# A change to a kernel

A Trainium2 kernel in Tile. Each change is traced through the code before it is run; then its result is given, and at the end why.

## The inputs

From the reference program:

~~~python
kernel_name = 'mk_adj_preln_d1_adj_768_a9e594'
def setup_inputs(seed: int = 0):
    np.random.seed(seed)
    _w = jnp.asarray
    def _rec_inputs():
        import jax
        import jax.numpy as jnp
        _gk = jax.random.key(seed)
        x = -0.0004039 + 1 * jax.random.normal(jax.random.fold_in(_gk, 1), (128, 64, 768), jnp.float32)
        _a = jax.random.bernoulli(jax.random.fold_in(_gk, 2), 0.0625, (128, 64, 64))
        _a = jnp.logical_or(_a, jnp.swapaxes(_a, -1, -2))
        _a = jnp.logical_or(_a, jnp.eye(64, dtype=bool))
        _af = _a.astype(jnp.float32)
        adj = _af
        return x, adj
    x, adj = _rec_inputs()
    def _L0_gnn_setup():
        import jax, jax.numpy as jnp
        import numpy as np
        B, S, H, L = (32, 512, 768, 2)
        def _layer_norm(z, a, b, eps=0.001):
            mu = jnp.mean(z, axis=-1, keepdims=True)
            sigma = jnp.std(z, axis=-1, keepdims=True, ddof=1)
            return (z - mu) / (sigma + eps) * a + b
        key = jax.random.key(seed)
        ks = jax.random.split(key, 6)
        hidden_state = jax.random.normal(ks[0], (B, S, H), dtype=jnp.float32)
        adjacency_matrix = (jax.random.uniform(ks[1], (B, S, S)) < 0.2).astype(jnp.float32)
        W_left = 0.05 * jax.random.normal(ks[2], (L, H, H), dtype=jnp.float32)
        W_right = 0.05 * jax.random.normal(ks[3], (L, H, H), dtype=jnp.float32)
        W_lin = 0.05 * jax.random.normal(ks[4], (L, H, H), dtype=jnp.float32)
        b_lin = jnp.zeros((L, H), dtype=jnp.float32)
        ln_a = jnp.ones((L, H), dtype=jnp.float32)
        ln_b = jnp.zeros((L, H), dtype=jnp.float32)
        return {'hidden_state': hidden_state, 'adjacency_matrix': adjacency_matrix, 'W_left': W_left, 'W_right': W_right, 'W_lin': W_lin, 'b_lin': b_lin, 'ln_a': ln_a, 'ln_b': ln_b}
    _L0_gnn_all = _L0_gnn_setup()
    _L0_gnn_in = {k: v for k, v in _L0_gnn_all.items() if k in ('W_left', 'W_right', 'W_lin', 'b_lin', 'ln_a', 'ln_b', )}
    del _L0_gnn_all
    return {
        "x": x,
        "adj": adj,
        "L0_gnn_W_left": _L0_gnn_in["W_left"],
        "L0_gnn_W_right": _L0_gnn_in["W_right"],
        "L0_gnn_W_lin": _L0_gnn_in["W_lin"],
        "L0_gnn_b_lin": _L0_gnn_in["b_lin"],
        "L0_gnn_ln_a": _L0_gnn_in["ln_a"],
        "L0_gnn_ln_b": _L0_gnn_in["ln_b"],
    }
~~~

## The kernel

This version passes the check below. Parts that the changes do not touch are left out, as marked.

~~~python
import math
from collections import deque
from contextlib import ExitStack
import concourse.bass as bass
import concourse.tile as tile
from concourse import mybir
from concourse._compat import with_exitstack
from concourse.masks import make_identity
F32 = mybir.dt.float32
I32 = mybir.dt.int32
AF = mybir.ActivationFunctionType
ALU = mybir.AluOpType
@with_exitstack
def kernel_body(
    ctx: ExitStack,
    tc: tile.TileContext,
    x: bass.AP,
    adj2: bass.AP,
    w_left: bass.AP,
    w_right: bass.AP,
    w_lin: bass.AP,
    b_lin: bass.AP,
# ... lines 23 to 25 left out
):
    nc = tc.nc
    B, S, H = x.shape
    L = w_lin.shape[0]
    P = 128
    C = H // P
    HH = H // 2
    K2 = 2
    D = K2 * P
    PAIR = P // S
    Q = 4
    T = Q * P
    TH = T // 2
    NB = B * S // T
    assert L == 2 and PAIR == 2 and C == 3 * K2 and TH == D
    EPS_IN, EPS_LN, EPS_ATT = 1e-5, 1e-3, 1e-10
    ISTEMPER = 1.0 / math.sqrt(H)
    const = ctx.enter_context(tc.tile_pool(name="const", bufs=1))
    wpool = ctx.enter_context(tc.tile_pool(name="weights", bufs=1))
    big = ctx.enter_context(tc.tile_pool(name="big", bufs=2))
    stat = ctx.enter_context(tc.tile_pool(name="stat", bufs=4))
    dram = ctx.enter_context(tc.tile_pool(name="dram", bufs=1, space=bass.MemoryType.DRAM))
    ps_st = ctx.enter_context(tc.tile_pool(name="ps_st", bufs=1, space=bass.MemoryType.PSUM))
    ps_aux = ctx.enter_context(tc.tile_pool(name="ps_aux", bufs=2, space=bass.MemoryType.PSUM))
    ctx.enter_context(tc.manual_schedule())
    NBB = T // S
# ... lines 52 to 54 left out
    none = [None]
    def put(slot, *fs):
        plan.setdefault(slot, []).extend(fs)
    def put_all(slot, fs, step=1):
        for f in fs:
            if f is not None:
                put(slot, f)
            slot += step
        return slot
    def run(slot):
        if slot in plan:
            for f in plan.pop(slot):
                f()
        elif idle:
            f = idle.popleft()
            if f is not None:
                f()
    SRC = {"l": w_left, "r": w_right, "n": w_lin}
    RAW = {8: (0, 1), 12: (1, 1), 9: (2, 1), 13: (2, 0), 3: (0, 2), 10: (1, 2), 11: (0, 0), 6: (1, 0), 14: (2, 2)}
    W_SUMS = ((5, "+", 8, 12), (9, "+", 9, 8), (8, "+", 8, 13), (0, "+", 5, 13), (4, "+", 3, 10),
# ... lines 75 to 77 left out
    T_SUMS = (("ta", "+", "B0", "B2"), ("u1", "-", "B3", "B2"), ("u2", "-", "u1", "B0"), ("u0", "-", "B5", "B4"),
              ("u3", "-", "B1", "u0"), ("td", "+", "B3", "B4"), ("tb", "-", "B5", "B1"), ("te", "-", "B0", "u3"),
              ("tc", "+", "B1", "u2"), ("tg", "+", "B2", "B4"), ("tf", "+", "B3", "B5"))
    ORDER = ((5, "X", "ta", "+2"), (8, "Z", "u1", "-0+2"), (0, "X", "u2", "+3"), (1, "Y", "u3", "-3"),
# ... lines 82 to 84 left out
    FIRST = {0: ("X", 5), 1: ("Z", 8), 3: ("Y", 1), 5: ("V", 6), 9: ("V", 7), 12: ("V", 13)}
    W = {}
    def paced(to, f):
        nc.vector.memset(to, 0.0)
        f()
    def load_w(l, kind):
        v = SRC[kind][l].rearrange("(c p) o -> p c o", p=P)
        t = W[l, kind] = [wpool.tile([P, K2, D], F32, name=f"w_{kind}_{s}") for s in range(len(ORDER))]
        def load(s, i, j):
            nc.sync.dma_start(t[s], v[:, j * K2:(j + 1) * K2, i * D:(i + 1) * D])
        if (l, kind) in ((0, "l"), (0, "r")):
            return [lambda s=s, ij=ij: load(s, *ij) for s, ij in RAW.items()]
        return [lambda s=s, ij=ij: paced(t[s][:, 0, :1], lambda: load(s, *ij)) for s, ij in RAW.items()]
    def centre(l):
        t = W[l, "n"]
        for j in range(3):
            blocks = [s for s, (_, jj) in RAW.items() if jj == j]
            m = stat.tile([P, 3, K2], F32, name="wm", bufs=2)
            mean = stat.tile([P, K2], F32, name="wmm", bufs=2)
            def mean_of(m=m, mean=mean):
                nc.vector.reduce_sum(mean, m.rearrange("p n c -> p c n"), axis=mybir.AxisListType.X)
                nc.vector.tensor_scalar_mul(mean, mean, 1.0 / H)
# ... lines 107 to 114 left out
    def added(eng, o, sign, a, b):
        (eng.tensor_add if sign == "+" else eng.tensor_sub)(o, a, b)
    def sums_w(l, kind, eng):
        t = W[l, kind]
        return [lambda o=o, s=s, a=a, b=b: added(eng, t[o], s, t[a], t[b]) for o, s, a, b in W_SUMS]
    def later(fs, apart):
        for f in fs:
            idle.extend(none * apart)
            idle.append(f)
    HT, TS = {}, {}
    cols = []
    def tokens_of(key):
        ht = HT[key]
        r = {f"B{2 * j + t}": ht[:, j * K2:(j + 1) * K2, t * TH:(t + 1) * TH] for j in range(3) for t in range(2)}
        r.update(TS.get(key, {}))
        return r
    def sums_t(key, eng=nc.gpsimd):
        ts = TS[key] = {}
        def one(o, s, m, n):
            t = big.tile([P, K2, TH], F32, name="ts", bufs=13)
            b = tokens_of(key)
            added(eng, t, s, b[m], b[n])
            ts[o] = t
        return [lambda x=x: one(*x) for x in T_SUMS]
    def put_sums_t(key, first, step, base):
        fs = sums_t(key)
        put_all(first, fs[:5], step)
        for f, s in zip(fs[5:], (21, 22, 23, 24, 25, 27)):
            put(max(base + s, first + 5 * step), f)
    def read(p, to, i, seen):
        what = ORDER[i][3]
        for n in range(0, len(what), 2):
            sign, o = what[n], int(what[n + 1])
            if o not in seen:
                seen.add(o)
                nc.scalar.activation(to(o), p, AF.Copy, scale=1.0 if sign == "+" else -1.0)
            else:
                added(nc.vector, to(o), sign, to(o), p)
    def column(name, src):
        t = const.tile([P, C], F32, name=name)
        nc.sync.dma_start(t, src.rearrange("(c p) -> p c", p=P))
        return t
    KEPT = [[dram.tile([P, C, T], F32, name=f"h{l}_{u}") for u in range(NB)] for l in range(L)]
    ROWS = [dram.tile([NBB, S, H], F32, name=f"z_{u}") for u in range(NB)]
    ATT = [[dram.tile([P, Q, S], F32, name=f"att{l}_{u}") for u in range(NB)] for l in range(L)]
    ident = const.tile([P, P], F32, name="ident")
    make_identity(nc, ident)
    eps_in = const.tile([P, 1], F32, name="eps_in")
    nc.gpsimd.memset(eps_in, EPS_IN)
    floor = const.tile([P, 1], F32, name="floor")
    nc.gpsimd.memset(floor, 1e-30)
    diff = const.tile([P, S], I32, name="diff")
    tri = const.tile([P, 2, S], F32, name="tri")
    for h in range(PAIR):
        r = slice(h * S, (h + 1) * S)
        nc.gpsimd.iota(diff[r], pattern=[[-1, S]], base=0, channel_multiplier=1)
    nc.vector.tensor_scalar(tri[:, 0, :], diff, 0.0, None, op0=ALU.is_le)
    nc.vector.tensor_scalar(tri[:, 1, :], diff, 0.0, None, op0=ALU.is_gt)
    def mean_var(mv, halves):
        st = stat.tile([P, 2, 6], F32, name="st")
        for n in range(2):
            nc.vector.bn_stats(st[:, n, :], halves[n])
        nc.vector.bn_aggr(mv, st)
    XR, KEEP = {}, {}
    START = (0, 2, 1, 3)
    def load_rows(l, u, pool):
        XR[l, u] = []
        if (l, u) == (0, 0):
            rows = x.rearrange("(n k h) s f -> n k (h s) f", k=Q, h=PAIR)
            for g in range(2):
                t = pool.tile([P, 2, H], F32, name="x", bufs=2)
                XR[l, u].extend([t[:, 0, :], t[:, 1, :]])
            for q in START:
                nc.sync.dma_start(XR[l, u][q], rows[0, q])
            return
        for g in range(2):
            t = pool.tile([P, 2, H], F32, name="x", bufs=2)
            for a in range(4):
                i = 4 * g + a
                src = x[u * NBB + i] if l == 0 else ROWS[u][i]
                nc.sync.dma_start(t[a * 32:(a + 1) * 32], src.rearrange("(k j) h -> j k h", k=2))
            XR[l, u].extend([t[:, 0, :], t[:, 1, :]])
    def load_h(which, l, u):
        ht = HT[which, l, u] = big.tile([P, C, T], F32, name="ht")
        nc.sync.dma_start(ht, KEPT[l][u])
    def affine(which, l, u, step=1):
        def part(c0):
            for c in range(c0, c0 + step):
                ht = HT[which, l, u][:, c, :]
                nc.scalar.activation(ht, ht, AF.Relu, bias=cols[1][:, c:c + 1], scale=cols[0][:, c:c + 1])
        return [lambda c=c: part(c) for c in range(0, C if l else 0, step)]
    def transpose_rows(l, u, pool):
        key, xr, todo = (1, l, u), XR[l, u], []
        if l == 0:
            mv = stat.tile([P, Q, 2], F32, name="mv0", bufs=2)
            sd = stat.tile([P, Q], F32, name="sd0", bufs=2)
            rs = stat.tile([P, Q], F32, name="rs0", bufs=2)
            nb = stat.tile([P, Q], F32, name="nb0", bufs=2)
            def scale(q0, q1):
                def deviation():
                    nc.scalar.activation(sd[:, q0:q1], mv[:, q0:q1, 1], AF.Sqrt, bias=eps_in)
                def inverse():
                    nc.vector.reciprocal(rs[:, q0:q1], sd[:, q0:q1])
                    nc.vector.scalar_tensor_tensor(nb[:, q0:q1], mv[:, q0:q1, 0], -1.0, rs[:, q0:q1],
                                                   op0=ALU.mult, op1=ALU.mult)
                return deviation, inverse
            def norm(q):
                nc.scalar.activation(xr[q], xr[q], AF.Relu, bias=nb[:, q:q + 1], scale=rs[:, q:q + 1])
            stats = [lambda q=q: mean_var(mv[:, q, :], [xr[q][:, :HH], xr[q][:, HH:]]) for q in range(Q)]
            norms = [lambda q=q: norm(q) for q in range(Q)]
            if u == 1:
                xb = pool.tile([P, H // 32, Q, 32], F32, name="xb", bufs=1)
                total, ss = (stat.tile([P, Q], F32, name=n, bufs=1) for n in ("total", "ss0"))
                def sums(q, to, **how):
                    nc.scalar.activation(xb[:, :, q, :], xr[q].rearrange("p (b j) -> p b j", j=32),
                                         accum_out=to[:, q:q + 1], **how)
                def inverse():
                    nc.scalar.activation(sd, ss, AF.Sqrt, bias=eps_in, scale=1.0 / H)
                    nc.vector.reciprocal(rs, sd)
                    nc.vector.tensor_mul(nb, total, rs)
                todo.extend([lambda q=q: sums(q, total, func=AF.Copy) for q in range(Q)])
                todo.append(lambda: nc.scalar.mul(total, total, -1.0 / H))
                todo.extend([lambda q=q: sums(q, ss, func=AF.Square, bias=total[:, q:q + 1]) for q in range(Q)])
                todo.extend([inverse, None] + norms)
            elif u:
                for f in stats + [lambda: [f() for f in scale(0, Q)]] + norms:
                    todo.extend([f, None])
            else:
                KEEP["nb"] = nb
                dev, inv = zip(*(scale(q, q + 1) for q in range(Q)))
                todo.extend([stats[START[0]], dev[START[0]]])
                for q, after in zip(START, START[1:] + (None,)):
                    if after is not None:
                        todo.append(stats[after])
                    todo.append(inv[q])
                    if after is not None:
                        todo.append(dev[after])
                    todo.append(norms[q])
        if (l, u) == (0, 0):
            ht = HT[key] = big.tile([P, C, T], F32, name="ht")
            def turn(n, q):
                if n < 2:
                    p = ps_aux.tile([P, 2, T], F32, name="aux")
                    banks = [p[:, 0], p[:, 1]]
                else:
                    banks = [ps_st.tile([P, 2 * TH], F32, name=m) for m in ("XY", "ZV")[n - 2]]
                for m, p in enumerate(banks):
                    for c in range(3):
                        nc.tensor.transpose(p[:, c * P:(c + 1) * P],
                                            xr[q][:, (3 * m + c) * P:(3 * m + c + 1) * P], ident)
                for m, p in enumerate(banks):
                    to = ht[:, 3 * m:3 * m + 3].rearrange("p c (a g s) -> p g c a s", a=4, g=2)
                    to = to[:, q // 2, :, q % 2 * 2:q % 2 * 2 + 2, :]
                    (nc.vector.tensor_copy if n < 2 else nc.scalar.copy)(
                        to, p[:, :3 * P].rearrange("p (c a s) -> p c a s", c=3, a=2))
            for n, q in enumerate(START):
                todo.append(lambda n=n, q=q: turn(n, q))
            todo.append(lambda: nc.sync.dma_start(KEPT[l][u], ht))
            return todo
        if (l, u) != (0, 1):
            xb = pool.tile([P, H // 32, Q, 32], F32, name="xb", bufs=1)
        def store():
            to = KEPT[l][u].rearrange("(b i) c t -> i c b t", b=4)
            for a in range(4):
                nc.sync.dma_start(to[:, :, :, a * P:(a + 1) * P],
                                  xb[a * 32:(a + 1) * 32].rearrange("i (c b) q j -> i c b (q j)", b=4))
        for q in range(Q):
            todo.append(lambda q=q: nc.vector.transpose(
                xb[:, :, q, :], xr[q].rearrange("p (b j) -> p b j", j=32)))
            todo.extend(none * ((l, u) != (0, 1)))
        todo.append(store)
        return todo
    def places(pool, shapes, names):
        for n in names:
            shape, bufs = shapes[n]
            pool.tile(shape, F32, name=n, bufs=bufs)
    def pass_one(l, aside):
        with tc.tile_pool(name=f"one{l}", bufs=2, reuse_waits="tile") as sp:
            ADJ, CHAIN, M = {}, {}, {}
# ... lines 294 to 296 left out
            def load_adj(u):
                ADJ[u] = sp.tile([P, Q, 2, S], F32, name="adj")
                for h in range(PAIR):
                    nc.sync.dma_start(ADJ[u][h * S:(h + 1) * S].rearrange("p s k i -> p s (k i)"), adj_t[u, h])
            def softmax(u):
                return [lambda: next(CHAIN[u], None)] * 8
            def prepare(u):
                todo = transpose_rows(l, u, sp)
                todo.append(lambda: load_h(1, l, u))
                if u + 1 < NB:
                    todo.append(lambda: load_rows(l, u + 1, sp))
                todo.extend(softmax(u - 2) if u > 1 else [])
                todo.append(lambda: load_adj(u))
                todo.extend(none * ((9 if u > 1 else 15) if l else 0))
                return todo + affine(1, l, u)
            def project(u, k, just):
# ... lines 313 to 316 left out
                for i, (at, t, _) in ((i, (o[1], o[2], o[3])) for i, o in enumerate(ORDER)):
                    new = i in FIRST
                    if new:
                        bank[at] = ps_st.tile([P, 2 * TH], F32, name=at)
# ... lines 321 to 328 left out
                    if i == 0 and k == 0:
                        if u:
                            scores(u - 1)
                        M[u] = sp.tile([P, C, NBB, 2, S], F32, name="m", bufs=1)
# ... lines 333 to 337 left out
            def scores(u):
                ht, m, adj = HT[1, l, u], M[u], ADJ[u]
                p = ps_aux.tile([P, 2, T], F32, name="aux")[:, 0].rearrange("p (q m) -> p q m", q=Q)
# ... lines 341 to 349 left out
                def chain():
                    wm = sp.tile([P, Q, 2, S], F32, name="wm", bufs=1)
                    for k in range(2):
                        nc.gpsimd.tensor_tensor(wm[:, :, k], adj[:, :, 1 - k],
                                                tri[:, k].unsqueeze(1).to_broadcast([P, Q, S]), op=ALU.mult)
                    yield
                    flat = wm.rearrange("p q k j -> p (q k j)")
                    for i in range(0, P, 32):
                        r = wm.rearrange("p q k j -> p q (k j)")[i:i + 32, :, i % S:i % S + 95]
                        nc.vector.tensor_tensor(r, p[i:i + 32, :, i % S:i % S + 95], r, op=ALU.mult)
                        if i % S:
                            yield
                    v = adj[:, :, 0, :]
                    nc.vector.tensor_add(v, wm[:, :, 0], wm[:, :, 1])
                    yield
                    nc.scalar.activation(v, v, AF.Exp, scale=ISTEMPER)
                    yield
                    nc.vector.tensor_mul(v, v, adj[:, :, 1, :])
                    s = stat.tile([P, Q], F32, name="s", bufs=2)
                    nc.vector.reduce_sum(s, v, axis=mybir.AxisListType.X)
                    yield
                    nc.vector.tensor_scalar_add(s, s, EPS_ATT)
                    nc.vector.reciprocal(s, s)
                    nc.vector.tensor_tensor(v, v, s.unsqueeze(2).to_broadcast([P, Q, S]), op=ALU.mult)
                    yield
                    at = flat[:, :Q * S].rearrange("p (g q i) -> p g q i", g=2, q=Q)
                    nc.vector.transpose(at.rearrange("p g q i -> p q g i"),
                                        v.rearrange("p q (g j) -> p q g j", g=2))
                    to = ATT[l][u].rearrange("(b g j) q (h i) -> b h g j q i", b=2, g=2, h=2)
                    for a in range(4):
                        for g in range(2):
                            nc.sync.dma_start(to[a // 2, a % 2, g], at[a * 32:(a + 1) * 32, g])
                CHAIN[u] = chain()
            just = {}
            if l == 0:
                load_rows(0, 0, sp)
                warm = stat.tile([P, 1], F32, name="warm", bufs=1)
                nc.scalar.activation(warm, eps_in, AF.Sqrt)
                nc.sync.dma_start(dram.tile([1, 8], F32, name="first"), XR[0, 0][START[0]][:1, :8])
                for f in load_w(0, "l") + load_w(0, "r"):
                    f()
                todo = transpose_rows(0, 0, sp)
                for f in todo[:-1]:
                    f()
                load_rows(0, 1, sp)
                todo[-1]()
                def hold(of):
                    t = stat.tile([P, 1], F32, name="hold", bufs=1)
                    nc.gpsimd.tensor_copy(t, of)
                ws, vs = sums_w(0, "l", nc.gpsimd), sums_w(0, "l", nc.vector)
                hold(KEEP["nb"][:, START[-1]:START[-1] + 1])
                for f in ws[:2]:
                    f()
                t, w = deque(sums_t((1, 0, 0), nc.vector)), deque(vs[2:])
                needs = ("t", "wt", "wt", "ttwww", "wwww", "w", "tw", "t", "ww", "ww", "", "t", "t", "t", "t")
                for i, what in enumerate(needs):
                    for f in [(t if c == "t" else w).popleft() for c in what]:
                        if i < 3:
                            f()
                        else:
                            just.setdefault(i - 3, []).append(f)
                assert not t and not w
            load_adj(0)
            if l == 0:
                cols.extend([column("a_col", ln_a[0]), column("b_col", ln_b[0])])
            else:
                load_rows(l, 1, sp)
                warm = stat.tile([P, 1], F32, name="warm", bufs=1)
# ... lines 418 to 451 left out
    rows = {}
    def row(name, src, n0, n1, to):
        rows[name] = to
        nc.sync.dma_start(to, bass.AP(tensor=src.tensor, offset=src.offset + n0, ap=[[0, P], [1, n1 - n0]]))
    def bias(l):
        t = big.tile([P, 4, D], F32, name="bias", bufs=1)
        later([lambda i=i, to=to: paced(t[:, to, :1], lambda: row(f"b{i}", b_lin[l], i * D, (i + 1) * D, t[:, to]))
               for i, to in enumerate((1, 2, 0))], 3)
        bm = stat.tile([P, 3], F32, name="bm", bufs=1)
        bs = stat.tile([P, 1], F32, name="bs", bufs=1)
        def mean():
            nc.vector.reduce_sum(bm, t[:, :3], axis=mybir.AxisListType.X)
            nc.vector.reduce_sum(bs, bm, axis=mybir.AxisListType.X)
        def centred():
            nc.vector.tensor_scalar_mul(bs, bs, -1.0 / H)
            nc.vector.tensor_scalar_add(t[:, :3], t[:, :3], bs)
        def combined():
            nc.vector.tensor_add(t[:, 1], t[:, 1], t[:, 0])
            nc.vector.tensor_add(t[:, 3], t[:, 1], t[:, 2])
        def negated(n):
            nc.vector.tensor_scalar_mul(t[:, n], t[:, n], -1.0)
        later([mean, centred, combined, lambda: negated(0), lambda: negated(2)], 3)
        return t
    AHEAD = []
    PRELOAD = {0: 0, 3: 1, 5: 2, 9: 3}
    def fresh(l, i, rs):
        bank = ps_st.tile([P, 2 * TH], F32, name=FIRST[i][0])
        b = bank.rearrange("p (r d) -> p r d", r=2)[:, :len(rs)]
        if i in PRELOAD:
            nc.scalar.copy(b, rows["bias", l][:, PRELOAD[i]].unsqueeze(1).to_broadcast([P, len(rs), D]))
        return b
    def pass_two(l, aside):
        last = l == L - 1
        with tc.tile_pool(name=f"two{l}", bufs=2, reuse_waits="tile") as sp:
            if last:
                for name, src in (("a", ln_a), ("b", ln_b)):
                    row(name, src[l], 0, H, sp.tile([P, H], F32, name=name, bufs=1))
            else:
                places(sp, {"hl": ([P, Q, H], 2), "at": ([P, Q, S], 3), "x": ([P, 2, H], 2),
                            "xb": ([P, H // 32, Q, 32], 1), "z": ([P, H], 3)}, ("hl", "at", "x", "xb", "z"))
            AT, HL = {}, {}
            def load(u):
                if (2, l, u) not in HT:
                    load_h(2, l, u)
                AT[u] = sp.tile([P, Q, S], F32, name="at", bufs=3)
                nc.sync.dma_start(AT[u], ATT[l][u])
            def context(u, r):
                hl, at = HL[u], AT[u]
                lo, hi = slice(0, S), slice(S, P)
                cx = [ps_aux.tile([P, 2, T], F32, name="aux") for _ in range(2)]
                for n in range(2):
                    for (j, k, i) in ((lo, 0, lo), (hi, 0, hi), (lo, 1, hi), (hi, 1, lo)):
                        q = r + 2 * k
                        m = n if j == lo else 1 - n
                        nc.tensor.matmul(cx[k][i, m, :HH], at[j, q, :], hl[j, q, m * HH:(m + 1) * HH],
                                         start=True, stop=True)
                return [c[:, :, :HH] for c in cx]
            def batch(r, k, h):
                return 4 * (h if k == 0 else 1 - h) + r + 2 * k
            XS = {}
            def last_block(u):
                rest = big.tile([P, C, T], F32, name="ht").rearrange("p c t -> p (c t)")
                rows["-b"] = sp.tile([P, H], F32, name="nb", bufs=1)
                for r in range(2):
                    XS[u, r] = [rest[:, n * H:(n + 1) * H] for n in (2 * r, 2 * r + 1)]
                def load(r):
                    for k in range(2):
                        for h in range(PAIR):
                            nc.sync.dma_start(XS[u, r][k][h * S:(h + 1) * S], x[u * NBB + batch(r, k, h)])
                put(1, lambda: load(1))
                put(6, lambda: nc.gpsimd.tensor_scalar_mul(rows["-b"], rows["b"], -1.0))
                put(20, lambda: load(0))
                for xs, slot in zip(XS[u, 1], (22, 40)):
                    put(slot, lambda xs=xs: nc.gpsimd.tensor_add(xs, xs, rows["b"]))
            def finish_last(u, r):
                cx = context(u, r)
                zs = [sp.tile([P, H], F32, name="z", bufs=4) for _ in range(2)]
                squares = sp.tile([P, Q, H], F32, name="hl", bufs=2)
                two = "p (n d) -> p n d"
                xs = XS[u, r]
                ss = [stat.tile([P, 1], F32, name="ss_e", bufs=2) for _ in range(2)]
                rs = [stat.tile([P, 1], F32, name="sd_e", bufs=2) for _ in range(2)]
                for k in (1, 0):
                    nc.scalar.activation(squares[:, k].rearrange(two, n=2), cx[k], AF.Square, accum_out=ss[k])
                    nc.vector.tensor_tensor(zs[1 - k].rearrange(two, n=2), cx[1 - k],
                                            rows["a"].rearrange(two, n=2), op=ALU.mult)
                    nc.scalar.activation(rs[k], ss[k], AF.Sqrt, bias=floor, scale=1.0 / (H - 1.0))
                for k in (1, 0):
                    nc.vector.tensor_scalar_add(rs[k], rs[k], EPS_LN)
                    nc.vector.reciprocal(rs[k], rs[k])
                    nc.vector.scalar_tensor_tensor(zs[k], zs[k], rs[k], rows["-b"], op0=ALU.mult, op1=ALU.max)
                    nc.vector.tensor_add(xs[k], xs[k], zs[k])
                    for h, queue in enumerate((nc.sync, nc.scalar)):
                        queue.dma_start(out[u * NBB + batch(r, k, h)], xs[k][h * S:(h + 1) * S])
                return []
            def residual(u, r):
                XS[u, r] = [sp.tile([P, H], F32, name="xr", bufs=4) for _ in range(2)]
                for k in range(2):
                    for h in range(PAIR):
                        nc.sync.dma_start(XS[u, r][k][h * S:(h + 1) * S], x[u * NBB + batch(r, k, h)])
            def finish(u, r):
                cx = context(u, r)
                zs = [sp.tile([P, H], F32, name="z", bufs=4 if last else 3) for _ in range(2)]
                if last and not u and not r:
                    residual(u, r)
                two = "p (n d) -> p n d"
                ss = stat.tile([P, 2], F32, name="ss")
                sd = stat.tile([P, 2], F32, name="sd1")
                rs = stat.tile([P, 2], F32, name="rs1")
                for k in range(2):
                    nc.scalar.activation(zs[k].rearrange(two, n=2), cx[k], AF.Square, accum_out=ss[:, k:k + 1])
                nc.scalar.activation(sd, ss, AF.Sqrt, bias=floor, scale=1.0 / (H - 1.0))
                def inverse():
                    nc.vector.tensor_scalar_add(rs, sd, EPS_LN)
                    nc.vector.reciprocal(rs, rs)
                def scaled(k):
                    if last:
                        nc.vector.scalar_tensor_tensor(
                            zs[k].rearrange(two, n=2), cx[k], rs[:, k:k + 1],
                            rows["a"].rearrange(two, n=2), op0=ALU.mult, op1=ALU.mult)
                        nc.gpsimd.tensor_add(zs[k], zs[k], rows["b"])
                        return
                    if (u, r, k) == (NB - 1, 1, 1):
                        nc.vector.tensor_scalar_mul(zs[k].rearrange(two, n=2), cx[k], rs[:, k:k + 1])
                    else:
                        nc.scalar.activation(zs[k].rearrange(two, n=2), cx[k], AF.Copy, scale=rs[:, k:k + 1])
                    for h in range(PAIR):
                        nc.sync.dma_start(ROWS[u][batch(r, k, h)], zs[k][h * S:(h + 1) * S])
                def done(k):
                    if last:
                        xs = XS[u, r]
                        nc.vector.scalar_tensor_tensor(xs[k], zs[k], 0.0, xs[k], op0=ALU.max, op1=ALU.add)
                        for h in range(PAIR):
                            nc.sync.dma_start(out[u * NBB + batch(r, k, h)], xs[k][h * S:(h + 1) * S])
                        if k and u + r < NB - 1:
                            residual(u + r, 1 - r)
                return [inverse] + [lambda k=k: scaled(k) for k in range(2)] + [lambda k=k: done(k) for k in range(2)]
            def linear(u, rs, base, ends, more):
                b, w = tokens_of((2, l, u)), W[l, "n"]
                if rs[0] == 0:
                    HL[u] = sp.tile([P, Q, H], F32, name="hl", bufs=2)
                hl, seen = HL[u], set()
                bank = {"X": AHEAD.pop()}
                early = {0: 3, 2: 5, 6: 9}
                for i, (s, at, t, _) in enumerate(ORDER):
                    if i in FIRST and i not in PRELOAD:
                        bank[at] = fresh(l, i, rs)
                    p = bank[at]
                    for n, r in enumerate(rs):
                        for c in range(K2):
                            nc.tensor.matmul(p[:, n], b[t][:, c, r * P:(r + 1) * P], w[s][:, c, :],
                                             start=(i in FIRST and i not in PRELOAD and n == c == 0),
                                             stop=(c == K2 - 1), skip_group_check=True)
                        if n == 0:
                            run(base + 2 * i)
                    read(p, lambda o: hl[:, o % 2 * 2 + rs[0]:o % 2 * 2 + rs[0] + len(rs), o // 2 * D:(o // 2 + 1) * D],
                         i, seen)
                    if i in early:
                        bank[FIRST[early[i]][0]] = fresh(l, early[i], rs)
                    if i == 11 and more:
                        AHEAD.append(fresh(l, 0, more))
                    if i in ends:
                        what, slots = ends[i]
                        for f, n in zip(finish(*what), slots):
                            put(n, f)
                    run(base + 2 * i + 1)
            load(0)
            for u in range(NB):
                turn = not last and u >= NB - 2
                if u + 1 < NB:
                    load(u + 1)
                    put_all(9 if u else 15, affine(2, l, u + 1))
                    put_sums_t((2, l, u + 1), 15 if u else 21, 1, 0)
                    if turn:
                        load_rows(1, 0, sp)
                        put_all(10, transpose_rows(1, 0, sp), 2)
                    if u in aside:
                        aside[u]()
                    ends = {}
                    if u:
                        ends = {0: ((u - 1, 0), (6, 7, 8, 11, 12)), 7: ((u - 1, 1), (20, 21, 22, 30, 30))}
                    linear(u, (0, 1), 0, ends, (0, 1) if u + 2 < NB else (0,))
                    for n in sorted(plan):
                        plan[n - 30] = plan.pop(n)
                else:
                    if turn:
                        load_h(1, 1, 0)
                        put_all(28, affine(1, 1, 0), 3)
                        put_sums_t((1, 1, 0), 38, 2, 30)
                        ends = ({0: ((u - 1, 0), (12, 13, 15, 19, 21)), 11: ((u - 1, 1), (34, 35, 36, 42, 44))},
                                {4: ((u, 0), (50, 51, 52, 56, 58))})
                    else:
                        last_block(u)
                        ends = ({0: ((u - 1, 0), (12, 13, 15, 19, 21)), 9: ((u - 1, 1), (28, 29, 30, 39, 41))},
                                {2: ((u, 0), (44, 48, 51, 61, 62))})
                    linear(u, (0,), 0, ends[0], (1,))
                    linear(u, (1,), 30, ends[1], ())
                    for n in sorted(plan):
                        run(n)
                    for f in (finish_last if last else finish)(u, 1):
                        f()
    def one_aside(l):
        def begin():
            later(load_w(l, "n"), 1)
            centre(l)
            later(sums_w(l, "n", nc.gpsimd), 3)
            rows["bias", l] = bias(l)
        return begin
    def two_aside(kind):
        def begin():
            later(load_w(1, kind), 1)
            later(sums_w(1, kind, nc.gpsimd), 3)
        return begin
    pass_one(0, {1: one_aside(0)})
    pass_two(0, {1: two_aside("l"), 2: two_aside("r")})
    pass_one(1, {1: one_aside(1)})
    pass_two(1, {})
def kernel(x, adj, L0_gnn_W_left, L0_gnn_W_right, L0_gnn_W_lin, L0_gnn_b_lin, L0_gnn_ln_a, L0_gnn_ln_b):
# ... lines 670 to 685 left out
    for name, a in given.items():
        arrays[f"in_{name}_dram"] = a = np.ascontiguousarray(a)
        args.append(nc.dram_tensor(f"in_{name}_dram", a.shape, mybir.dt.from_np(a.dtype), kind="ExternalInput").ap())
    args.append(nc.dram_tensor("out_0_dram", x.shape, F32, kind="ExternalOutput").ap())
# ... lines 690 to 694 left out
~~~

## The check

Each version is built for the chip and then run in the instruction-level simulator with its race detector on. The run must end, and the outputs must be finite and agree with the reference within bounds. A version can fail by a data race, a semaphore race, a deadlock, NaN or inf, wrong values, a read of memory that it has not written, or a refusal by the build. The simulator fills memory that was never written with NaN and refuses most reads of bytes that still belong to an earlier tile. Tile gives a tile its slot at its first write; tiles of one tag take their slots in the order in which the code first writes them, while other ready work may be reordered; a deadlock over slots is found when the kernel is built.

## Change 1, to the kernel above

~~~diff
--- before.py
+++ after.py
@@ -157,25 +157,27 @@
     KEPT = [[dram.tile([P, C, T], F32, name=f"h{l}_{u}") for u in range(NB)] for l in range(L)]
     ROWS = [dram.tile([NBB, S, H], F32, name=f"z_{u}") for u in range(NB)]
     ATT = [[dram.tile([P, Q, S], F32, name=f"att{l}_{u}") for u in range(NB)] for l in range(L)]
-    ident = const.tile([P, P], F32, name="ident")
-    make_identity(nc, ident)
     eps_in = const.tile([P, 1], F32, name="eps_in")
     nc.gpsimd.memset(eps_in, EPS_IN)
     floor = const.tile([P, 1], F32, name="floor")
     nc.gpsimd.memset(floor, 1e-30)
-    diff = const.tile([P, S], I32, name="diff")
     tri = const.tile([P, 2, S], F32, name="tri")
-    for h in range(PAIR):
-        r = slice(h * S, (h + 1) * S)
-        nc.gpsimd.iota(diff[r], pattern=[[-1, S]], base=0, channel_multiplier=1)
-    nc.vector.tensor_scalar(tri[:, 0, :], diff, 0.0, None, op0=ALU.is_le)
-    nc.vector.tensor_scalar(tri[:, 1, :], diff, 0.0, None, op0=ALU.is_gt)
+    KEEP = {}
+    def constants(pool):
+        KEEP["ident"] = pool.tile([P, P], F32, name="ident", bufs=1)
+        make_identity(nc, KEEP["ident"])
+        diff = pool.tile([P, S], I32, name="diff", bufs=1)
+        for h in range(PAIR):
+            r = slice(h * S, (h + 1) * S)
+            nc.gpsimd.iota(diff[r], pattern=[[-1, S]], base=0, channel_multiplier=1)
+        nc.vector.tensor_scalar(tri[:, 0, :], diff, 0.0, None, op0=ALU.is_le)
+        nc.vector.tensor_scalar(tri[:, 1, :], diff, 0.0, None, op0=ALU.is_gt)
     def mean_var(mv, halves):
-        st = stat.tile([P, 2, 6], F32, name="st")
+        st = stat.tile([P, 2, 6], F32, name="st", bufs=2)
         for n in range(2):
             nc.vector.bn_stats(st[:, n, :], halves[n])
         nc.vector.bn_aggr(mv, st)
-    XR, KEEP = {}, {}
+    XR = {}
     START = (0, 2, 1, 3)
     def load_rows(l, u, pool):
         XR[l, u] = []
@@ -261,7 +263,7 @@
                 for m, p in enumerate(banks):
                     for c in range(3):
                         nc.tensor.transpose(p[:, c * P:(c + 1) * P],
-                                            xr[q][:, (3 * m + c) * P:(3 * m + c + 1) * P], ident)
+                                            xr[q][:, (3 * m + c) * P:(3 * m + c + 1) * P], KEEP["ident"])
                 for m, p in enumerate(banks):
                     to = ht[:, 3 * m:3 * m + 3].rearrange("p c (a g s) -> p g c a s", a=4, g=2)
                     to = to[:, q // 2, :, q % 2 * 2:q % 2 * 2 + 2, :]
@@ -382,6 +384,7 @@
                 CHAIN[u] = chain()
             just = {}
             if l == 0:
+                constants(sp)
                 load_rows(0, 0, sp)
                 warm = stat.tile([P, 1], F32, name="warm", bufs=1)
                 nc.scalar.activation(warm, eps_in, AF.Sqrt)
@@ -487,13 +490,11 @@
                 for name, src in (("a", ln_a), ("b", ln_b)):
                     row(name, src[l], 0, H, sp.tile([P, H], F32, name=name, bufs=1))
             else:
-                places(sp, {"hl": ([P, Q, H], 2), "at": ([P, Q, S], 3), "x": ([P, 2, H], 2),
-                            "xb": ([P, H // 32, Q, 32], 1), "z": ([P, H], 3)}, ("hl", "at", "x", "xb", "z"))
+                places(sp, {"hl": ([P, Q, H], 2), "at": ([P, Q, S], 2), "x": ([P, 2, H], 2),
+                            "xb": ([P, H // 32, Q, 32], 1), "z": ([P, H], 4)}, ("hl", "at", "x", "xb", "z"))
             AT, HL = {}, {}
-            def load(u):
-                if (2, l, u) not in HT:
-                    load_h(2, l, u)
-                AT[u] = sp.tile([P, Q, S], F32, name="at", bufs=3)
+            def load_at(u):
+                AT[u] = sp.tile([P, Q, S], F32, name="at", bufs=2)
                 nc.sync.dma_start(AT[u], ATT[l][u])
             def context(u, r):
                 hl, at = HL[u], AT[u]
@@ -506,6 +507,24 @@
                         nc.tensor.matmul(cx[k][i, m, :HH], at[j, q, :], hl[j, q, m * HH:(m + 1) * HH],
                                          start=True, stop=True)
                 return [c[:, :, :HH] for c in cx]
+            def context_block(u):
+                hl, at = HL[u], AT[u]
+                lo, hi = slice(0, S), slice(S, P)
+                aux = [ps_aux.tile([P, 2, T], F32, name="aux") for _ in range(2)]
+                x, y = (ps_st.tile([P, 2 * TH], F32, name=n) for n in "XY")
+                wide = {(1, 0): y, (1, 1): x, (0, 0): aux[0][:, 0], (0, 1): aux[0][:, 1]}
+                parts = {}
+                for r in (1, 0):
+                    for k in range(2):
+                        parts[r, k] = [wide[r, k], aux[1][:, r, k * D:(k + 1) * D]]
+                    rows_at = ((lo, 0, lo), (hi, 0, hi), (lo, 1, hi), (hi, 1, lo))
+                    first = [(j, k, i, int(j == hi)) for j, k, i in rows_at]
+                    then = [(j, k, i, int(j == lo)) for j, k, i in rows_at[1::2] + rows_at[::2]]
+                    for j, k, i, n in first + then:
+                        q = r + 2 * k
+                        nc.tensor.matmul(parts[r, k][n][i], at[j, q, :], hl[j, q, n * T:T + n * D],
+                                         start=True, stop=True)
+                return parts
             def batch(r, k, h):
                 return 4 * (h if k == 0 else 1 - h) + r + 2 * k
             XS = {}
@@ -529,8 +548,8 @@
                 squares = sp.tile([P, Q, H], F32, name="hl", bufs=2)
                 two = "p (n d) -> p n d"
                 xs = XS[u, r]
-                ss = [stat.tile([P, 1], F32, name="ss_e", bufs=2) for _ in range(2)]
-                rs = [stat.tile([P, 1], F32, name="sd_e", bufs=2) for _ in range(2)]
+                of = stat.tile([P, 2, 2], F32, name="of", bufs=1)
+                ss, rs = ([of[:, n, k:k + 1] for k in range(2)] for n in range(2))
                 for k in (1, 0):
                     nc.scalar.activation(squares[:, k].rearrange(two, n=2), cx[k], AF.Square, accum_out=ss[k])
                     nc.vector.tensor_tensor(zs[1 - k].rearrange(two, n=2), cx[1 - k],
@@ -549,15 +568,66 @@
                 for k in range(2):
                     for h in range(PAIR):
                         nc.sync.dma_start(XS[u, r][k][h * S:(h + 1) * S], x[u * NBB + batch(r, k, h)])
+            def finish_block(u, more):
+                parts = context_block(u)
+                tiles = ((0, 0), (0, 1), (1, 0), (1, 1))
+                zs = {t: sp.tile([P, H], F32, name="z", bufs=4) for t in tiles}
+                cut = (slice(0, T), slice(T, H))
+                for t in ((1, 1), (1, 0)):
+                    nc.vector.tensor_copy(zs[t][:, cut[0]], parts[t][0])
+                    parts[t][0] = zs[t][:, cut[0]]
+                    if t == (1, 1):
+                        AHEAD.append(fresh(l, 0, more))
+                ss = stat.tile([P, Q, 2], F32, name="ssb", bufs=2)
+                sd = stat.tile([P, Q], F32, name="sdb", bufs=2)
+                rs = stat.tile([P, Q], F32, name="rsb", bufs=2)
+                def squares(t):
+                    junk = zs[0, t[1]]
+                    for n in range(2):
+                        nc.scalar.activation(junk[:, cut[n]], parts[t][n], AF.Square,
+                                             accum_out=ss[:, 2 * t[0] + t[1], n:n + 1])
+                def deviation():
+                    nc.vector.reduce_sum(sd, ss, axis=mybir.AxisListType.X)
+                    nc.scalar.activation(sd, sd, AF.Sqrt, bias=floor, scale=1.0 / (H - 1.0))
+                def inverse():
+                    nc.vector.tensor_scalar_add(rs, sd, EPS_LN)
+                    nc.vector.reciprocal(rs, rs)
+                def scaled(t):
+                    by = rs[:, 2 * t[0] + t[1]:2 * t[0] + t[1] + 1]
+                    for n in range(2):
+                        to = zs[t][:, cut[n]]
+                        if last:
+                            nc.vector.scalar_tensor_tensor(to, parts[t][n], by, rows["a"][:, cut[n]],
+                                                           op0=ALU.mult, op1=ALU.mult)
+                        else:
+                            nc.scalar.activation(to, parts[t][n], AF.Copy, scale=by)
+                    if last:
+                        nc.gpsimd.tensor_add(zs[t], zs[t], rows["b"])
+                    else:
+                        kept(u, *t, zs[t])
+                order = ((1, 1), (1, 0), (0, 0), (0, 1))
+                put_each = lambda slots, f: [put(n, lambda t=t: f(t)) for n, t in zip(slots, order)]
+                put_each((25, 26, 28, 29), squares)
+                put(30, deviation)
+                put(32, inverse)
+                put_each((33, 34, 35, 36), scaled)
+                if last:
+                    put_each((37, 39, 41, 43), lambda t: added_to(u, *t, zs[t]))
+            def kept(u, r, k, z):
+                for h in range(PAIR):
+                    nc.sync.dma_start(ROWS[u][batch(r, k, h)], z[h * S:(h + 1) * S])
+            def added_to(u, r, k, z):
+                xs = XS[u, r][k]
+                nc.vector.scalar_tensor_tensor(xs, z, 0.0, xs, op0=ALU.max, op1=ALU.add)
+                for h in range(PAIR):
+                    nc.sync.dma_start(out[u * NBB + batch(r, k, h)], xs[h * S:(h + 1) * S])
             def finish(u, r):
                 cx = context(u, r)
-                zs = [sp.tile([P, H], F32, name="z", bufs=4 if last else 3) for _ in range(2)]
-                if last and not u and not r:
-                    residual(u, r)
+                zs = [sp.tile([P, H], F32, name="z", bufs=4) for _ in range(2)]
                 two = "p (n d) -> p n d"
-                ss = stat.tile([P, 2], F32, name="ss")
-                sd = stat.tile([P, 2], F32, name="sd1")
-                rs = stat.tile([P, 2], F32, name="rs1")
+                ss = stat.tile([P, 2], F32, name="ss", bufs=2)
+                sd = stat.tile([P, 2], F32, name="sd1", bufs=2)
+                rs = stat.tile([P, 2], F32, name="rs1", bufs=2)
                 for k in range(2):
                     nc.scalar.activation(zs[k].rearrange(two, n=2), cx[k], AF.Square, accum_out=ss[:, k:k + 1])
                 nc.scalar.activation(sd, ss, AF.Sqrt, bias=floor, scale=1.0 / (H - 1.0))
@@ -575,16 +645,10 @@
                         nc.vector.tensor_scalar_mul(zs[k].rearrange(two, n=2), cx[k], rs[:, k:k + 1])
                     else:
                         nc.scalar.activation(zs[k].rearrange(two, n=2), cx[k], AF.Copy, scale=rs[:, k:k + 1])
-                    for h in range(PAIR):
-                        nc.sync.dma_start(ROWS[u][batch(r, k, h)], zs[k][h * S:(h + 1) * S])
+                    kept(u, r, k, zs[k])
                 def done(k):
                     if last:
-                        xs = XS[u, r]
-                        nc.vector.scalar_tensor_tensor(xs[k], zs[k], 0.0, xs[k], op0=ALU.max, op1=ALU.add)
-                        for h in range(PAIR):
-                            nc.sync.dma_start(out[u * NBB + batch(r, k, h)], xs[k][h * S:(h + 1) * S])
-                        if k and u + r < NB - 1:
-                            residual(u + r, 1 - r)
+                        added_to(u, r, k, zs[k])
                 return [inverse] + [lambda k=k: scaled(k) for k in range(2)] + [lambda k=k: done(k) for k in range(2)]
             def linear(u, rs, base, ends, more):
                 b, w = tokens_of((2, l, u)), W[l, "n"]
@@ -608,18 +672,23 @@
                          i, seen)
                     if i in early:
                         bank[FIRST[early[i]][0]] = fresh(l, early[i], rs)
-                    if i == 11 and more:
+                    if i == 11 and more and 12 not in ends:
                         AHEAD.append(fresh(l, 0, more))
                     if i in ends:
                         what, slots = ends[i]
-                        for f, n in zip(finish(*what), slots):
-                            put(n, f)
+                        if slots:
+                            for f, n in zip(finish(*what), slots):
+                                put(n, f)
+                        else:
+                            finish_block(what, more)
                     run(base + 2 * i + 1)
-            load(0)
+            if (2, l, 0) not in HT:
+                load_h(2, l, 0)
             for u in range(NB):
                 turn = not last and u >= NB - 2
+                put(4, lambda u=u: load_at(u))
                 if u + 1 < NB:
-                    load(u + 1)
+                    load_h(2, l, u + 1)
                     put_all(9 if u else 15, affine(2, l, u + 1))
                     put_sums_t((2, l, u + 1), 15 if u else 21, 1, 0)
                     if turn:
@@ -628,8 +697,13 @@
                     if u in aside:
                         aside[u]()
                     ends = {}
-                    if u:
-                        ends = {0: ((u - 1, 0), (6, 7, 8, 11, 12)), 7: ((u - 1, 1), (20, 21, 22, 30, 30))}
+                    if 0 < u < NB - 2:
+                        ends = {12: (u - 1, None)}
+                    elif u:
+                        ends = {5: ((u - 1, 0), (16, 17, 18, 24, 26)), 11: ((u - 1, 1), (28, 29, 30, 37, 39))}
+                    if last and u:
+                        for r, slot in enumerate((14, 18)):
+                            put(slot, lambda u=u, r=r: residual(u - 1, r))
                     linear(u, (0, 1), 0, ends, (0, 1) if u + 2 < NB else (0,))
                     for n in sorted(plan):
                         plan[n - 30] = plan.pop(n)
@@ -638,11 +712,13 @@
                         load_h(1, 1, 0)
                         put_all(28, affine(1, 1, 0), 3)
                         put_sums_t((1, 1, 0), 38, 2, 30)
-                        ends = ({0: ((u - 1, 0), (12, 13, 15, 19, 21)), 11: ((u - 1, 1), (34, 35, 36, 42, 44))},
+                        ends = ({1: ((u - 1, 0), (13, 14, 16, 20, 22)), 11: ((u - 1, 1), (34, 35, 36, 42, 44))},
                                 {4: ((u, 0), (50, 51, 52, 56, 58))})
                     else:
                         last_block(u)
-                        ends = ({0: ((u - 1, 0), (12, 13, 15, 19, 21)), 9: ((u - 1, 1), (28, 29, 30, 39, 41))},
+                        for r, slot in enumerate((2, 14)):
+                            put(slot, lambda r=r: residual(u - 1, r))
+                        ends = ({1: ((u - 1, 0), (13, 14, 16, 20, 22)), 9: ((u - 1, 1), (28, 29, 30, 39, 41))},
                                 {2: ((u, 0), (44, 48, 51, 61, 62))})
                     linear(u, (0,), 0, ends[0], (1,))
                     linear(u, (1,), 30, ends[1], ())
~~~

### Trace

1. The diff in order.
   - `ident` and `diff` move from `const` to `constants(pool)`, called with `sp` of pass one. `tri` stays.
   - `st` goes to 2 buffers. `KEEP` is defined earlier. `turn` reads `KEEP["ident"]`.
   - `places`: `at` 3 to 2, `z` 3 to 4. `load` becomes `load_at`, run at slot 4.
   - New `context_block` uses both `aux` tiles plus banks X and Y.
   - `finish_last`: one `of` tile replaces the `ss_e` and `sd_e` tiles.
   - New `finish_block`, `kept` and `added_to`. `finish` gets stat tiles with 2 buffers.
   - `linear`: `AHEAD` is skipped at 11 when 12 is in `ends`; `finish_block` runs at 12.
   - The `ends` slots change, and `residual` calls move to slots.

2. Constants. `constants(sp)` precedes `load_rows(0, 0, sp)` and every `turn`. `make_identity` and both iotas write before their reads: `diff[0:64]` and `diff[64:128]`, then `tri`. The tiles live in a pool open through pass 0, and the printed reader of `ident` is `turn` for (0,0). That closes it.

3. Coverage in `context_block`. T=512, D=256, and the columns `n*T:T+n*D` are 0:512 and 512:768. `first` holds (lo,0,lo,n0), (hi,0,hi,n1), (lo,1,hi,n0), (hi,1,lo,n1). `then` holds (hi,0,hi,n0), (hi,1,lo,n0), (lo,0,lo,n1), (lo,1,hi,n1). Every output half gets both column parts, with the same q, j and i as `context`. Values agree.

4. Do two row tiles meet in a bank and quadrant? The Trainium skill's PSUM page calls that a collision. Bank `aux[1][:, r]`, low quadrants, gets (hi,1,lo,n1) and later (lo,0,lo,n1). Between them stand two hi matmuls of 512 columns on the first one's row tile, and matmuls complete in program order. The high quadrants have a wider gap. Adjacent lo/hi pairs always name different banks: wide, aux1, wide, aux1, wide, wide, aux1, aux1, the last two both on lo. From r=1 to r=0 the sequence goes lo to lo. Both k share aux1 with `start=True`, but each output is one matmul on disjoint columns, so cleared bits harm no sum. No collision shows.

5. Is bank X free at i=12? The passing code reallocates X at i=11, so its last use is no later. Y's last use lies in ORDER lines left out; nothing is guessed. After the block, x is copied to `zs[1,1]` before `fresh(l, 0, more)` takes X again. y is copied to `zs[1,0]`, and the next Y is taken at i=0 of the following unit. `AHEAD` gets one entry per unit: u=0 at 11, u=1..13 in the block, u=14 at 11 with more=(0,), u=15 at 11 with more=(1,). One pop each matches.

6. `aux` has 2 buffers and the block takes both. Readers end with scaled at 33..36, which become 3..6. The next takers are i=12, or at u=14 i=5 (after slot 10). (13,0) is scaled at 17, 18, before i=11 takes both. (13,1) is scaled at 29 and at 30, which becomes 0; at u=15, i=1 follows run(2). (14,0) ends at 16 before i=9 or 11; (14,1) ends at 30 or 36. For the last pass (15,0) starts after slot 34, and for pass 0 after 38. All readers are issued before the next taker.

7. `z`, 4 buffers, slots at first write. Block order of first writes: (1,1), (1,0), then junk `zs[0,1]`, then `zs[0,0]`. In the last pass their readers are `added_to` at 37,39,41,43, i.e. 7 for (1,1), 9 for (1,0), 11 for (0,0), 13 for (0,1). At u=14 `finish(13,0)` writes two new tiles after run(10), taking the slots of (1,1) and (1,0), both done. `finish(13,1)` after 22 takes the other two. `finish(14,0)` at u=15 follows 26 of u=14; `finish(14,1)` at i=9 follows slots 7 and 9. A middle unit takes four at i=12, after 13. No tile is taken while a later reader is still unissued.

8. Block arithmetic. `ss[:, 2r+k, n]` gets all eight sums at 25,26,28,29; `run(25)` comes after the `put` in the same trip. `deviation` at 30 sums both halves, `inverse` at 32, then `scaled`. For r=1 the wide part is in `zs` and is scaled in place, after its square. Junk goes only to r=0 tiles, whose data is still in PSUM. Operands are VectorE and ScalarE on PSUM or SBUF in F32; GpSimd touches only SBUF. Legal.

9. `at`, 2 buffers. `load_at(u)` at slot 4 replaces AT[u-2], last read in unit u-1 at i=12 or 11. At u=15 the `finish(14,0)` at i=1 reads AT[14]. `hl` keeps 2: HL[u-1] is read in unit u, and HL[u+1] is taken afterwards.

10. `xr`, 4 buffers. `residual(u-1, 0/1)` at 14 and 18 follows `added_to` up to 13. At u=14 the reads are 24,26 and 37,39. At u=15 slot 2 replaces the tiles read at 24,26, and slot 14 those read at 7,9. XS[15,0] still comes from `last_block`, loaded at 20.

11. Could `idle` be starved, leaving pass 1 weights unwritten? The `needs` strings hold 15 w, so W_SUMS has 17 entries. Each kind queues 9·2 + 17·4 = 86, so 172 for both. Free slots in pass two of layer 0: u=1 has 15 occupied, 15 free. u=2..13 have 20 occupied, 10 free, 120 in all. u=14 occupies 22 and frees 8. u=15 frees 20 in the first half and 10 in the second. The total is 173, which covers 172. It is tight, and whether pass one adds slack lies partly in lines left out.

12. Space in pass two of layer 0: weights 45·2048 = 92160; `big` 24576+26624+4096 = 55296; `sp` 24576+2048+12288+12288+12288 = 63488. The sum is 210944 against about 212,800, leaving about 1,900. `const` at 32-byte rounding is 32+32+512+32+32 = 640. `stat`, with the new 2-buffer tags, is about 1184. That gives 212768, just under, with any stat tile in the left-out lines uncounted. The smaller `st`, merged `of` and moved `ident` are part of what makes it fit; before, two extra `st` buffers and 768 bytes of constants would have overrun.

13. `load_h(2, l, u + 1)` is now unconditional. Only a pre-loaded (2,l,u + 1) would differ, and the printed lines set none. `of` unpacks into two lists of [P,1] columns and is used once. Slots 30 and up shift by 30 without collisions.

14. Weighing. No ordering or value fault was found. The riskiest new access is the shared X/Y banks at i=12; for X it is closed by the earlier reallocation at i=11 and by the copy before `fresh`. What remains is the thin SBUF margin and Y's unseen last use. The forecast is a pass.

Verdict before the run: it passes the check (chance of passing: 77 in 100).

### Result

The version failed with a data race.

~~~text
PsumBankConflict: PSUM bank conflict (core 0): PE WRITE(aux_6487) and the earlier PE WRITE(aux_6487) both use PSUM bank 5, partitions 0-31, and nothing orders them: the earlier instruction is PE instruction #3596 and engine PE is only synchronized with PE instructions through #3588. PSUM collision: two Tensor Engine matmuls from different row tiles (stationary operands at SBUF partitions 64 and 0, tiling mode 64x64) write the same PSUM bank quadrant (partitions 0-63 and 0-63) without ordering. The PE array runs different row tiles of one tiling mode concurrently; on trn2 this is NRT error 1004 (PSUM_COLLISION) at 4 or more fp32 columns per matmul and silently wrong sums at 1-2 columns.
Prior Instruction I-6493 :  PE Matmult out=[dt.float32@aux_6487_set+768:[[1024, 64], [1, 256]]] in=[dt.float32@hl_6245_set+199424:[[3072, 64], [1, 256]], dt.float32@at_6262_set+16576:[[256, 64], [1, 64]]] start_tensor_calc=True stop_tensor_calc=True tile_size=(64, 64) tile_position=(64, 0) 
Current Instruction I-6496 :  PE Matmult out=[dt.float32@aux_6487_set+512:[[1024, 64], [1, 256]]] in=[dt.float32@hl_6245_set+1280:[[3072, 64], [1, 256]], dt.float32@at_6262_set+64:[[256, 64], [1, 64]]] start_tensor_calc=True stop_tensor_calc=True tile_size=(64, 64) tile_position=(0, 0) 
~~~

## Trying a fix

The message sets two matmuls in one aux tile. Earlier, PE #3596, I-6493: row tile 64, column 768, so `(hi, 1, lo, 1)` at r=1. Current, I-6496: row tile 0, column 512, so `(lo, 0, lo, 1)`. Both fill bank 5, partitions 0-63. PE is synchronized only through #3588; the intervening `(hi, 0, hi, 0)` and `(hi, 1, lo, 0)` do not order the pair for the checker, so step 4 fails. The line `aux[1][:, r, k * D:(k + 1) * D]` puts both k in one bank; each output half then has two row tiles, the high one too. A repair must give every bank and half one row tile. Banking by k does so for both r, as in `context`, without another bank; the `wide` parts already comply.

~~~diff
--- before.py
+++ after.py
@@ -517,5 +517,5 @@
                 for r in (1, 0):
                     for k in range(2):
-                        parts[r, k] = [wide[r, k], aux[1][:, r, k * D:(k + 1) * D]]
+                        parts[r, k] = [wide[r, k], aux[1][:, k, r * D:(r + 1) * D]]
                     rows_at = ((lo, 0, lo), (hi, 0, hi), (lo, 1, hi), (hi, 1, lo))
                     first = [(j, k, i, int(j == hi)) for j, k, i in rows_at]
~~~

Bank k=0 now takes low partitions only from row tile 0 and high ones only from row tile 64; bank k=1 the reverse, for both r. The four 256-column parts stay disjoint and each is one matmul, so no sum depends on cleared bits. All block matmuls still precede the readers, and tile sizes and slots are unchanged. The remaining risk is a fault later in the run that this early stop hid, such as the thin `idle` margin. Chance of passing: 88 in 100.

The patched version passed the check.

The run confirms the repair in the simulator; the patched version was not run on a chip. The patch cures the fault: it swaps the places of the `(1, 0)` and `(0, 1)` parts in `aux[1]`, adds no wait and keeps `context_block` whole. "each is one matmul" is false: each part takes two, one per output half. "A repair must give every bank and half one row tile" is too strong: a real ordering between the row tiles would also do.

## Why change 1 failed

Two TensorE writes from different row tiles of one tiling mode into one bank and quadrant need a real ordering, even at disjoint columns. The Trainium skill's PSUM page leaves that synchronisation to software. Before the change, `context` took one `cx[k]` tile per `k`, so each bank and output half had one row tile.

Chip harm is unclear and was not run: a real overlap would give error 1004, but two matmuls of the first row tile stand between the pair.

The trace in hindsight. Step 4 found the very pair and closed it wrongly: "Between them stand two hi matmuls of 512 columns on the first one's row tile, and matmuls complete in program order." Its facts about the sequence are right. It assumed without checking that spacing and in-order completion amount to synchronisation. The Trainium skill's TensorE page gives in-order starts and ends for tiles that run concurrently, so that order does not exclude overlap.

Listing the writers per bank and quadrant would have shown the mix.

Step 14's "No ordering or value fault was found" falls with step 4. The recounted sums in steps 11 and 12 (172 queue entries, 210944 bytes) hold. The trace named no second fault, and the patched version's pass shows none.

To carry over. When a change repacks the PSUM outputs of matmuls whose operands span fewer than 128 partitions, list for each bank and quadrant the stationary start partition of every writer. Two different row tiles of one tiling mode there need a real ordering; intervening matmuls and disjoint columns do not satisfy the checker.
